# A change to a kernel

A Trainium2 kernel in Tile. Each change is traced through the code before it is run; then its result is given, and at the end why.

## The inputs

From the reference program:

~~~python
kernel_name = 'mk_conv_attn_hybrid_d2_conv_nchw256_1e4387'
~~~

The reference program's inputs, by name, type and shape:

~~~text
x: float32 [4, 256, 64, 64]
L0_conv_w_off: float32 [27, 256, 3, 3]
L0_conv_b_off: float32 [27]
L0_conv_w_conv: float32 [256, 256, 3, 3]
L1_attn_gamma: float32 [256]
L1_attn_beta: float32 [256]
L1_attn_Wq: float32 [256, 256]
L1_attn_Wk: float32 [256, 256]
L1_attn_Wv: float32 [256, 256]
L1_attn_Wg: float32 [256, 256]
L1_attn_bg: float32 [256]
L1_attn_Wo: float32 [256, 256]
L1_attn_bo: float32 [256]
L1_ffn_router_w: float32 [8, 256]
L1_ffn_w1: float32 [8, 256, 256]
L1_ffn_b1: float32 [8, 256]
L1_ffn_w2: float32 [8, 256, 256]
L1_ffn_b2: float32 [8, 256]
~~~

## The kernel

This version passes the check below. Parts that the changes do not touch are left out, as marked.

~~~python
import math
from contextlib import ExitStack
import concourse.bass as bass
import concourse.tile as tile
from concourse import mybir
from concourse.masks import make_identity
from concourse._compat import with_exitstack
F32 = mybir.dt.float32
I32 = mybir.dt.int32
AF = mybir.ActivationFunctionType
ALU = mybir.AluOpType
AX = mybir.AxisListType
PSUM = bass.MemoryType.PSUM
DRAM = bass.MemoryType.DRAM
P = 128
B, C, H, W = 4, 256, 64, 64
HW = H * W
NCH = C // P
# ... lines 19 to 21 left out
QUAD = 32
TH, TW = H + 2, W + 3
HEADS, DHEAD = 8, 32
NE = 8
CR = C + NE
BLK = 512
NT = BLK // P
RB = BLK // W
STEPS = NR * K2
NGB = 10
AHEAD = NGB + 1
LOAD_AHEAD = 6
FIRST = 32
PERIOD = 22
# ... lines 36 to 44 stand in the diff
@with_exitstack
def conv_attn_moe_kernel(
    ctx: ExitStack,
    tc: tile.TileContext,
    x: bass.AP,
    w_off: bass.AP,
    b_off: bass.AP,
    w_conv: bass.AP,
    gamma: bass.AP,
    beta: bass.AP,
    wq: bass.AP,
    wk: bass.AP,
    wv: bass.AP,
    wg: bass.AP,
# ... lines 59 to 67 left out
):
    nc = tc.nc
    V, S, T, G = nc.vector, nc.scalar, nc.tensor, nc.gpsimd
    const = ctx.enter_context(tc.tile_pool(name="const", bufs=1))
    dram = ctx.enter_context(tc.tile_pool(name="dram", bufs=1, space=DRAM))
    ident = const.tile([P, P], F32, name="ident")
# ... lines 74 to 78 left out
    def block_diagonal(pool, name, size, value):
# ... lines 80 to 82 left out
        G.affine_select(
            out=mv, in_=mv, compare_op=ALU.is_ge, fill=0.0, base=0,
            pattern=[[-size, P // size], [0, size]], channel_multiplier=1,
        )
        G.affine_select(
            out=mv, in_=mv, compare_op=ALU.is_ge, fill=0.0, base=size - 1,
            pattern=[[size, P // size], [0, size]], channel_multiplier=-1,
# ... lines 90 to 93 left out
        with nc.allow_non_contiguous_dma(reason="a small vector, one element per partition"):
# ... lines 95 to 103 left out
    def routed(rows, rw, ps_turned, ps_out, pool, name):
        pr = ps_out.tile([P, len(rows), NE], F32, name=f"{name}_pr", tag="om")
        for n, w in enumerate(rows):
            tp = ps_turned.tile([P, C], F32, name=f"{name}_tp{n}", tag="tp")
# ... lines 108 to 119 left out
    def in_turn(ins, others):
        for other in others:
            tc.add_manual_dep(
                ins.ins, other.ins.name,
                mybir.DependencyInfo(mybir.DependencyClass.NoSync, mybir.DependencyReason.DATA),
                reason="order of issue",
# ... lines 126 to 137 left out
    def layernorm(pool, dst, src, name, twice=False):
        st = pool.tile([P, NT, V.BN_STATS_DIM], F32, name=f"{name}_st", tag="ln_st")
# ... lines 140 to 150 left out
    t1 = [
        [dram.tile([P, NT, CR], F32, name=f"t1_{b}_{j}") for j in range(NBLK)]
        for b in range(B)
    ]
    with ExitStack() as actx:
# ... lines 156 to 161 left out
        asm = actx.enter_context(tc.tile_pool(name="a_sm", bufs=5))
        ast = actx.enter_context(tc.tile_pool(name="a_stage", bufs=2))
        ps_tp = actx.enter_context(tc.tile_pool(name="ps_tp", bufs=4, space=PSUM))
        ps_om = actx.enter_context(tc.tile_pool(name="ps_om", bufs=2, space=PSUM))
# ... lines 166 to 181 left out
        for ch in range(NCH):
# ... lines 183 to 197 left out
        for ch in range(NCH):
# ... lines 199 to 223 left out
        def pieces(b):
            out_ = []
            xr = xraw[b]
            st = asm.tile([P, NCH, NBLK, V.BN_STATS_DIM], F32, name=f"gst{b}", tag="gst", bufs=1)
# ... lines 228 to 232 left out
            rs = asm.tile([P, NCH], F32, name=f"rs{b}", tag="grs", bufs=2)
# ... lines 234 to 238 left out
            def group_of(src):
                pm.append(ps_om.tile([P, NCH], F32, name=f"pm{b}_{len(pm)}", tag="om"))
# ... lines 241 to 246 left out
            def shift():
                V.scalar_tensor_tensor(nb, gm, -1.0, rs, ALU.mult, ALU.mult)
# ... lines 249 to 265 left out
            def block(q):
# ... lines 267 to 269 left out
                def norm(ch):
# ... lines 271 to 278 left out
                    S.activation(
                        t["xs"][:, ch, lo - y0 : hi - y0], xrv[:, ch, lo:hi], AF.Identity,
                        bias=nb[:, ch : ch + 1], scale=rs[:, ch : ch + 1],
                    )
                def turn(i):
                    xc = t["xs"][:, :, 1 : RB + 1].rearrange("p ch y x -> p ch (y x)")
                    t["tp"] = ps_tp.tile([P, C], F32, name=f"tpx{b}_{q}_{i}", tag="tp")
# ... lines 286 to 306 left out
                def rows_of(n):
                    if n == 0:
                        t["po"] = ps_om.tile([3 * QUAD, RB, W], F32, name=f"po{b}_{q}", tag="om")
# ... lines 310 to 316 left out
                def shifted(kj):
                    ps = slice(kj * QUAD, (kj + 1) * QUAD)
                    to = slice(max(0, 1 - kj), W - max(0, kj - 1))
# ... lines 320 to 334 left out
                at = n + q * PERIOD
# ... lines 336 to 359 left out
            def placed():
                V.tensor_tensor(
                    tmp("pos", "pos"),
                    om[:, :, : 2 * K2].rearrange("p r (k two) -> p two r k", two=2),
                    grid, ALU.add,
                )
# ... lines 366 to 423 left out
        def corner0(n):
            b, r, k = split(n)
            ss[n] = asm.tile([P, C], F32, name=f"s{n}", tag="s")
            first = S.activation(
# ... lines 428 to 443 left out
            tps[n] = ps_tp.tile([P, C], F32, name=f"tps{n}", tag="tp")
# ... lines 445 to 484 left out
        order = {nc.vector.engine, nc.scalar.engine, nc.tensor.engine, nc.gpsimd.engine}
        with tc.manual_schedule(engines=order):
            total = B * STEPS
# ... lines 488 to 494 left out
            for n in range(total + 2):
                b, at = divmod(n + LOAD_AHEAD, STEPS)
# ... lines 497 to 508 left out
                if 0 < n <= total:
# ... lines 510 to 512 left out
                for fn in todo.pop(n, ()):
                    fn()
                if n % 2 == 0 and n + NGB < total:
                    g = gather(n + NGB)
                    tc.add_manual_dep(
                        g.ins, last_corner[n + 1].ins.name,
                        mybir.DependencyInfo(
                            mybir.DependencyClass.Sync, mybir.DependencyReason.DATA
                        ),
                        reason="the next gather's buffer",
# ... lines 523 to 532 stand in the diff
        return state[b][j].rearrange("p (t c) -> p t c", c=C)
    def transpose_in(psum_pool, src, name):
        for ch in range(NCH):
            tp = psum_pool.tile([P, BLK], F32, name=f"{name}_{ch}", tag="tp")
            for i in range(NT):
                T.transpose(
                    tp[:, i * P : (i + 1) * P], src[:, i, ch * P : (ch + 1) * P], ident
                )
            yield ch, tp
    att_pool = ctx.enter_context(tc.tile_pool(name="att", bufs=1))
    att = att_pool.tile([P, NCH, B, B], F32, name="att")
    def project(psum_pool, w, src, ch, name):
        ps = psum_pool.tile([P, BLK], F32, name=name, tag="mm")
        for ci in range(NCH):
            T.matmul(
# ... lines 548 to 551 left out
    route_pool = ctx.enter_context(tc.tile_pool(name="route", bufs=1))
    wctx = ctx.enter_context(ExitStack())
    dw = wctx.enter_context(tc.tile_pool(name="d_w", bufs=1))
    wv_sb = load_weight(dw, wv, "wv_sb")
    wg_sb = load_weight(dw, wg, "wg_sb")
    rw_sb = load_weight(dw, router_w, "rw_sb")
    wo_sb = dw.tile([P, NCH, CR], F32, name="wo_sb")
    nc.sync.dma_start(wo_sb[:, :, :C], wo.rearrange("(ch p) o -> p ch o", p=P))
# ... lines 560 to 566 stand in the diff
        bs = bctx.enter_context(tc.tile_pool(name="b_s", bufs=2))
        bqk = bctx.enter_context(tc.tile_pool(name="b_qk", bufs=2 * B + 3))
        ps_tp = bctx.enter_context(tc.tile_pool(name="ps_tpb", bufs=3, space=PSUM))
        ps_mm = bctx.enter_context(tc.tile_pool(name="ps_mmb", bufs=4, space=PSUM))
        wq_sb = load_weight(bw, wq, "wq_sb")
        wk_sb = load_weight(bw, wk, "wk_sb")
        with ExitStack() as ectx:
            et = ectx.enter_context(tc.tile_pool(name="e_t", bufs=1))
            ps_e = ectx.enter_context(tc.tile_pool(name="ps_e", bufs=1, space=PSUM))
            routed([wo_sb[:, ch, :] for ch in range(NCH)], rw_sb, ps_tp, ps_e, et, "wo")
            alike = et.tile([P, NCH, P], F32, name="alike")
            V.tensor_copy(alike, bo_c.unsqueeze(2).to_broadcast([P, NCH, P]))
# ... lines 579 to 589 left out
        for j in range(NBLK):
            qs, ks = [], []
            for b in range(B):
                rows = bt.tile([P, NT, CR], F32, name=f"bt{b}_{j}", tag="t")
# ... lines 594 to 620 left out
        pl = ps_mm.tile([P, NCH * B * B], F32, name="pl", tag="mm")
        T.matmul(pl, head_sum, per_ch.rearrange("p ch n -> p (ch n)"), start=True, stop=True)
        rows = NCH * B
        lg = bw.tile([P, rows, B], F32, name="lg")
        V.tensor_scalar(lg, pl.rearrange("p (r t) -> p r t", t=B), ATT_SCALE, None, ALU.mult)
        mx = bw.tile([P, rows], F32, name="mx")
        V.tensor_reduce(mx, lg, AX.X, ALU.max)
        V.tensor_tensor(
            lg, lg, mx.unsqueeze(2).to_broadcast([P, rows, B]), ALU.subtract
        )
        S.activation(lg, lg, AF.Exp)
        V.tensor_reduce(mx, lg, AX.X, ALU.add)
        V.reciprocal(mx, mx)
        V.tensor_tensor(
# ... lines 635 to 642 stand in the diff
    rank = route_pool.tile([P, NE], F32, name="rank")
    V.tensor_copy(rank, rank_i)
    base0_i = route_pool.tile([P, NE], I32, name="base0_i")
    G.iota(base0_i, pattern=[[CAP, NE]], base=0, channel_multiplier=0)
    base0 = route_pool.tile([P, NE], F32, name="base0")
    V.tensor_copy(base0, base0_i)
    earlier = route_pool.tile([P, P], F32, name="earlier")
    G.memset(earlier, 1.0)
    G.affine_select(
        out=earlier, in_=earlier, compare_op=ALU.is_gt, fill=0.0, base=0,
        pattern=[[1, P]], channel_multiplier=-1,
    )
    not_earlier = route_pool.tile([P, P], F32, name="not_earlier")
    V.tensor_tensor(not_earlier, earlier, ones, ALU.subtract)
    same_expert = route_pool.tile([P, NE, NG], F32, name="same_expert")
    G.memset(same_expert, 1.0)
    G.memset(same_expert[:, :, 0:1], 0.0)
    place_i = route_pool.tile([P, NT], I32, name="place_i")
    G.iota(place_i, pattern=[[1, NT]], base=0, channel_multiplier=NT)
# ... lines 662 to 667 stand in the diff
        return ap.unsqueeze(1).to_broadcast([P, NG, NE])
    def first_max(pool, lg, name, which):
        m = pool.tile([P, NG], F32, name=f"m{which}_{name}", tag=f"top_m{which}")
        V.tensor_reduce(m, lg, AX.X, ALU.max)
        oh = pool.tile([P, NG, NE], F32, name=f"oh{which}_{name}", tag=f"top_oh{which}", bufs=1)
        V.tensor_tensor(oh, lg, over_experts(m), ALU.is_equal)
        V.tensor_tensor(oh, oh, over_tiles(rank), ALU.mult)
        mr = pool.tile([P, NG], F32, name=f"mr{which}_{name}", tag=f"top_mr{which}")
# ... lines 676 to 690 stand in the diff
                    os_[j, s_] = bt.tile(
                        [P, NCH, BLK], F32, name=f"mix{s_}_{j}", tag="o", bufs=B
                    )
            pv = pvs[j, t_, ch] = project(
                ps_mm, wv_sb, channel_major(t_, j), ch, f"pv{t_}_{j}_{ch}"
            )
            if t_ == 0:
                for s_ in range(B):
                    S.activation(
                        os_[j, s_][:, ch, :], pv, AF.Copy, scale=att[:, ch, s_, 0:1]
                    )
        def mixed(j, t_, ch, images=range(B)):
            for s_ in images:
                o, a = os_[j, s_][:, ch, :], att[:, ch, s_, t_ : t_ + 1]
                V.scalar_tensor_tensor(o, pvs[j, t_, ch], a, o, ALU.mult, ALU.add)
        def gate(j, b):
            g = gs[j, b] = bt.tile([P, NCH, BLK], F32, name=f"gate{b}_{j}", tag="g")
            for ch in range(NCH):
                S.activation(
                    g[:, ch, :],
                    project(ps_mm, wg_sb, channel_major(b, j), ch, f"pg{b}_{j}_{ch}"),
                    AF.Sigmoid, bias=bg_c[:, ch : ch + 1],
                )
        def residual(j, b):
            for i in range(0, NT, 2):
                t = ts[j, b, i] = bt.tile(
                    [P, 2, CR], F32, name=f"dt{b}_{j}_{i}", tag="t", bufs=4
                )
                nc.sync.dma_start(t, t1[b][j][:, i : i + 2])
                V.tensor_tensor(t, t, bo_sb.unsqueeze(1).to_broadcast([P, 2, CR]), ALU.add)
        def gated(j, b):
            o, g = os_[j, b], gs.pop((j, b))
            for ch in range(NCH):
                V.tensor_tensor(o[:, ch, :], o[:, ch, :], g[:, ch, :], ALU.mult)
        def output(j, b):
            o = os_.pop((j, b))
            for i in range(0, NT, 2):
                po = ps_o.tile([P, 2, BLK], F32, name=f"po{b}_{j}_{i}", tag="po")
                pos_[j, b, i] = po
                for n in range(2):
                    for ch in range(NCH):
                        T.matmul(
                            po[:, n, :CR], o[:, ch, (i + n) * P : (i + n + 1) * P],
# ... lines 734 to 740 stand in the diff
                    bs.tile([P, NG], F32, name=f"{n}{j}", tag=n) for n in ("rstd", "shift")
# ... lines 742 to 758 stand in the diff
                bs, mv[:, :, 1], NT, f"l3_{b}_{j}", into=lns[j][0][:, b * NT : (b + 1) * NT]
            )
            in_turn(issued[-1], scattered)
            scattered.clear()
            lns[j, b] = mv
        def shift(j, b):
            r, nb = (x[:, b * NT : (b + 1) * NT] for x in lns[j])
# ... lines 766 to 781 stand in the diff
        def pick(j):
            r, nb = lns.pop(j)
            lg = ss.pop(j)
            mean = bs.tile([P, NG, NE], F32, name=f"mean{j}", tag="lg", bufs=1)
            V.tensor_tensor(mean, over_tiles(rsum), over_experts(nb), ALU.mult)
            V.tensor_tensor(lg, lg, over_experts(r), ALU.mult)
            V.tensor_tensor(lg, lg, mean, ALU.add)
            m1, oh1, mr1 = first_max(bs, lg, f"{j}", 1)
            V.scalar_tensor_tensor(lg, oh1, -3.0e38, lg, ALU.mult, ALU.add)
            m2, oh2, _ = first_max(bs, lg, f"{j}", 2)
            dl = bs.tile([P, NG], F32, name=f"dl{j}", tag="dl")
            V.tensor_tensor(dl, m1, m2, ALU.subtract)
            S.activation(gates[:, j, 0], dl, AF.Sigmoid)
            S.activation(gates[:, j, 1], dl, AF.Sigmoid, scale=-1.0)
            for b in range(B):
                S.copy(us[j, b][:, :, C + 1], mr1[:, b * NT : (b + 1) * NT])
            c = bs.tile([P, NE, NG], F32, name=f"c{j}", tag="c", bufs=1)
            V.tensor_tensor(c.rearrange("p e n -> p n e"), oh1, oh2, ALU.add)
            upto = bs.tile([P, NE, NG], F32, name=f"upto{j}", tag="upto", bufs=1)
            V.tensor_tensor_scan(
                upto.rearrange("p e n -> p (e n)"),
                same_expert.rearrange("p e n -> p (e n)"),
                c.rearrange("p e n -> p (e n)"), 0.0, ALU.mult, ALU.add,
            )
            picked[j] = c, upto, oh1, oh2
        def count(j):
            c, upto, oh1, oh2 = picked[j]
            pp = ps_s.tile([P, NE * NG + NE], F32, name=f"pp{j}", tag="small")
            of_tiles = pp[:, : NE * NG]
            T.matmul(of_tiles, ones, upto.rearrange("p e n -> p (e n)"), start=True, stop=False)
            T.matmul(
                of_tiles, not_earlier, c.rearrange("p e n -> p (e n)"), start=False, stop=True
            )
            T.matmul(pp[:, NE * NG :], ones, upto[:, :, NG - 1], start=True, stop=True)
            picked[j] = pp, oh1, oh2
        waiting = []
# ... lines 818 to 824 stand in the diff
                ALU.add,
            )
            after = bs.tile([P, NE], F32, name=f"base{j}", tag="base")
            V.tensor_tensor(after, pp[:, NE * NG :], base, ALU.add)
            bases[j] = after
            slots = bs.tile([P, 2, NG], I32, name=f"slots{j}", tag="slots")
            for k, oh in enumerate((oh1, oh2)):
                V.tensor_tensor(oh, oh, pos, ALU.mult)
# ... lines 833 to 844 stand in the diff
                in_turn(s, issued[-1:])
                scattered.append(s)
# ... lines 847 to 879 stand in the diff
            residual(j, 1)
            value(j, 3, 1)
            mixed(j, 2, 1)
            gate(j, 1)
            for b in range(2):
                mixed(j, 3, 0, [b])
                mixed(j, 3, 1, [b])
                gated(j, b)
            output(j, 0)
            gate(j, 2)
            for ch in range(NCH):
                mixed(j, 3, ch, [2, 3])
# ... lines 892 to 901 left out
            scatter(4)
            output(j, 2)
            residual(j, 2)
            gated(j, 3)
            output(j, 3)
            shift(j, 1)
            normed(j, 1)
            added(j, 2)
            stats(j, 2)
            scatter(5)
            residual(j, 3)
            shift(j, 2)
            normed(j, 2)
# ... lines 915 to 1091 stand in the diff
    from concourse.bass_utils import run_bass_kernel_spmd
    a = {n: np.asarray(v) for n, v in inputs.items()}
    laid = {
        "x": a["x"],
        "w_off": a["L0_conv_w_off"].transpose(1, 2, 3, 0).reshape(C, K2, NOFF),
        "b_off": a["L0_conv_b_off"],
        "w_conv": a["L0_conv_w_conv"].transpose(1, 2, 3, 0).reshape(C, K2, C),
# ... lines 1099 to 1115 left out
    for name, v in laid.items():
        v = np.ascontiguousarray(v)
        arrays[f"in_{name}"] = v
        args.append(
            nc.dram_tensor(f"in_{name}", v.shape, mybir.dt.from_np(v.dtype), kind="ExternalInput").ap()
        )
    args.append(nc.dram_tensor("out_0", (B, C, H, W), F32, kind="ExternalOutput").ap())
# ... lines 1123 to 1126 left out
~~~

## The check

Each version is built for the chip and then run in the instruction-level simulator with its race detector on. The run must end, and the outputs must be finite and agree with the reference within bounds. A version can fail by a data race, a semaphore race, a deadlock, NaN or inf, wrong values, a read of memory that it has not written, or a refusal by the build. The simulator fills memory that was never written with NaN and refuses most reads of bytes that still belong to an earlier tile. Tile gives a tile its slot at its first write; tiles of one tag take their slots in the order in which the code first writes them, while other ready work may be reordered; a deadlock over slots is found when the kernel is built.

## Change 1, to the kernel above

~~~diff
--- before.py
+++ after.py
@@ -36,9 +36,17 @@
 NBLK = HW // BLK
 GROUP = 8
 EPS = 1e-5
-TOK = B * HW
-CAP = TOK + BLK
-NTILE = (2 * TOK + NE * (BLK - 1)) // BLK
+HALVES = 2
+HB = NBLK // HALVES
+TOK = B * HB * BLK
+TB = 256
+NTB = TB // P
+CAP = TOK + TB
+NTILE = (2 * TOK + NE * (TB - 1)) // TB
+W1ROW = NCH * C + NCH
+WROW = W1ROW + NCH * C + C
+FETCH = 3
+XTS, YS = 5, 4
 NG = B * NT
 ROW = C + 4
 ATT_SCALE = 1.0 / math.sqrt(DHEAD) / math.sqrt(HW)
@@ -523,10 +531,20 @@
                     )
                     gather(n + NGB + 1)
     state_pool = ctx.enter_context(tc.tile_pool(name="state", bufs=1))
+    STATE = BLK * C // P
+    early_state = state_pool.tile([P, HB * B * STATE], F32, name="early_state")
     state = [
-        [state_pool.tile([P, BLK * C // P], F32, name=f"st{b}_{j}") for j in range(NBLK)]
+        [
+            early_state[:, (j * B + b) * STATE : (j * B + b + 1) * STATE] if j < HB
+            else state_pool.tile([P, STATE], F32, name=f"st{b}_{j}")
+            for j in range(NBLK)
+        ]
         for b in range(B)
     ]
+    t2 = {
+        (b, j): dram.tile([P, NT, C], F32, name=f"t2_{b}_{j}")
+        for b in range(B) for j in range(HB)
+    }
     def channel_major(b, j):
         return state[b][j].rearrange("p (ch n) -> p ch n", ch=NCH)
     def token_major(b, j):
@@ -560,7 +578,7 @@
     bo_sb = dw.tile([P, CR], F32, name="bo_sb")
     nc.sync.dma_start(bo_sb[:, :C], bo.partition_broadcast(P))
     bo_c = per_channel(bo, "bo_c")
-    rsum = dw.tile([P, NE], F32, name="rsum")
+    rsum = route_pool.tile([P, NE], F32, name="rsum")
     with ExitStack() as bctx:
         bw = bctx.enter_context(tc.tile_pool(name="b_w", bufs=1))
         bt = bctx.enter_context(tc.tile_pool(name="b_t", bufs=3))
@@ -635,8 +653,8 @@
             att.rearrange("p ch s t -> p (ch s) t"), lg,
             mx.unsqueeze(2).to_broadcast([P, rows, B]), ALU.mult,
         )
-    xs_rows = dram.tile([NE * CAP + BLK, ROW], F32, name="xs_rows")
-    ys_rows = dram.tile([2 * TOK, C], F32, name="ys_rows")
+    xs_rows = [dram.tile([NE * CAP + TB, ROW], F32, name=f"xs_rows{g}") for g in range(HALVES)]
+    ys_rows = [dram.tile([2 * TOK, C], F32, name=f"ys_rows{g}") for g in range(HALVES)]
     gates = route_pool.tile([P, NBLK, 2, NG], F32, name="gates")
     rank_i = route_pool.tile([P, NE], I32, name="rank_i")
     G.iota(rank_i, pattern=[[-1, NE]], base=NE, channel_multiplier=0)
@@ -662,6 +680,10 @@
     place = route_pool.tile([P, NT, ROW - C], F32, name="place")
     G.memset(place, 0.0)
     V.tensor_copy(place[:, :, 0], place_i)
+    plan_pool = ctx.enter_context(tc.tile_pool(name="plan", bufs=1, side="right"))
+    no_row = plan_pool.tile([P, ROW], F32, name="no_row")
+    G.memset(no_row, 0.0)
+    G.memset(no_row[:, C : C + 1], float(TOK))
     def over_experts(ap):
         return ap.unsqueeze(2).to_broadcast([P, NG, NE])
     def over_tiles(ap):
@@ -676,15 +698,14 @@
         V.tensor_reduce(mr, oh, AX.X, ALU.max)
         V.tensor_tensor(oh, oh, over_experts(mr), ALU.is_equal)
         return m, oh, mr
+    bu = ctx.enter_context(tc.tile_pool(name="d_u", bufs=B + 2, side="right"))
+    bs = ctx.enter_context(tc.tile_pool(name="d_s", bufs=2, side="right"))
+    ps_s = ctx.enter_context(tc.tile_pool(name="ps_sd", bufs=1, space=PSUM))
     with ExitStack() as bctx:
         bt = bctx.enter_context(tc.tile_pool(name="d_t", bufs=2))
-        bu = bctx.enter_context(tc.tile_pool(name="d_u", bufs=B + 2))
-        bs = bctx.enter_context(tc.tile_pool(name="d_s", bufs=2))
         ps_mm = bctx.enter_context(tc.tile_pool(name="ps_mmd", bufs=3, space=PSUM))
         ps_o = bctx.enter_context(tc.tile_pool(name="ps_od", bufs=2, space=PSUM))
-        ps_s = bctx.enter_context(tc.tile_pool(name="ps_sd", bufs=1, space=PSUM))
         ts, gs, os_, pvs, pos_, lns, us, ss, bases = {}, {}, {}, {}, {}, {}, {}, {}, {}
-        bases[-1] = base0
         def value(j, t_, ch):
             if t_ == 0 and ch == 0:
                 for s_ in range(B):
@@ -734,7 +755,7 @@
                             wo_sb[:, ch, :], start=(ch == 0), stop=(ch == NCH - 1),
                         )
         def added(j, b):
-            t2 = token_major(b, j)
+            r = token_major(b, j)
             if b == 0:
                 ss[j] = bs.tile([P, NG, NE], F32, name=f"s{j}", tag="s")
                 lns[j] = tuple(
@@ -742,17 +763,19 @@
                 )
             for i in range(0, NT, 2):
                 po, t = pos_.pop((j, b, i)), ts.pop((j, b, i))
-                V.tensor_tensor(t2[:, i : i + 2, :], po[:, :, :C], t[:, :, :C], ALU.add)
+                V.tensor_tensor(r[:, i : i + 2, :], po[:, :, :C], t[:, :, :C], ALU.add)
                 n = b * NT + i
                 V.tensor_tensor(
                     ss[j][:, n : n + 2, :], po[:, :, C:CR], t[:, :, C:], ALU.add
                 )
+            if j < HB:
+                nc.sync.dma_start(t2[b, j], r)
         def stats(j, b):
-            t2 = token_major(b, j)
+            x_ = token_major(b, j)
             st = bs.tile([P, NT, V.BN_STATS_DIM], F32, name=f"l3st{b}_{j}", tag="ln_st")
             mv = bs.tile([P, NT, V.BN_AGGR_DIM], F32, name=f"l3mv{b}_{j}", tag="ln_mv")
             for i in range(NT):
-                V.bn_stats(st[:, i, :], t2[:, i, :])
+                V.bn_stats(st[:, i, :], x_[:, i, :])
             for i in range(NT):
                 V.bn_aggr(mv[:, i, :], st[:, i, :])
             rstd_of(
@@ -766,16 +789,16 @@
             mv = lns.pop((j, b))
             V.scalar_tensor_tensor(nb, mv[:, :, 0], -1.0, r, ALU.mult, ALU.mult)
         def normed(j, b):
-            t2 = token_major(b, j)
+            x_ = token_major(b, j)
             r, nb = lns[j]
             u = us[j, b] = bu.tile([P, NT, ROW], F32, name=f"u{b}_{j}", tag="u")
             S.activation(
-                u[:, :, C:], place, AF.Copy, bias=float((b * NBLK + j) * BLK)
+                u[:, :, C:], place, AF.Copy, bias=float((b * HB + j % HB) * BLK)
             )
             for i in range(NT):
                 n = b * NT + i
                 S.activation(
-                    u[:, i, :C], t2[:, i, :], AF.Identity,
+                    u[:, i, :C], x_[:, i, :], AF.Identity,
                     bias=nb[:, n : n + 1], scale=r[:, n : n + 1],
                 )
         picked = {}
@@ -818,7 +841,7 @@
         scattered = []
         def placed(j):
             pp, oh1, oh2 = picked.pop(j)
-            base = bases[j - 1]
+            base = bases[j - 1] if j % HB else base0
             pos = bs.tile([P, NG, NE], F32, name=f"pos{j}", tag="lg", bufs=1)
             V.tensor_tensor(
                 pos, pp[:, : NE * NG].rearrange("p (e n) -> p n e", n=NG), over_tiles(base),
@@ -833,12 +856,15 @@
                 row = bs.tile([P, NG], F32, name=f"row{j}_{k}", tag="row")
                 V.tensor_reduce(row, oh, AX.X, ALU.add)
                 V.tensor_copy(slots[:, k], row)
-            waiting.extend((us[j, n // NT], slots, n, k) for n in range(NG) for k in range(2))
+            waiting.extend(
+                (us[j, n // NT], slots, n, k, xs_rows[j // HB])
+                for n in range(NG) for k in range(2)
+            )
         def scatter(most):
             for _ in range(min(most, len(waiting))):
-                u, slots, n, k = waiting.pop(0)
+                u, slots, n, k, rows_ = waiting.pop(0)
                 s = G.indirect_dma_start(
-                    out=xs_rows,
+                    out=rows_,
                     out_offset=bass.IndirectOffsetOnAxis(ap=slots[:, k, n : n + 1], axis=0),
                     in_=u[:, n % NT, :], in_offset=None,
                 )
@@ -847,33 +873,26 @@
                 tc.declare_no_dep(s.ins, group="scatter", reason="disjoint rows")
                 tc.add_to_no_dep_group("scatter", s.ins)
         def block(j):
-            now, last = j < NBLK, j > 0
-            if now:
-                value(j, 0, 0)
-                value(j, 0, 1)
-                value(j, 1, 0)
-                value(j, 1, 1)
-                residual(j, 0)
+            last = j > 0
+            value(j, 0, 0)
+            value(j, 0, 1)
+            value(j, 1, 0)
+            value(j, 1, 1)
+            residual(j, 0)
             if last:
                 shift(j - 1, 3)
                 normed(j - 1, 3)
-            if now:
-                gate(j, 0)
+            gate(j, 0)
             if last:
                 pick(j - 1)
-            if now:
-                value(j, 2, 0)
-                mixed(j, 1, 0)
+            value(j, 2, 0)
+            mixed(j, 1, 0)
             if last:
                 count(j - 1)
-            if now:
-                value(j, 2, 1)
-                mixed(j, 1, 1)
+            value(j, 2, 1)
+            mixed(j, 1, 1)
             if last:
                 placed(j - 1)
-            if not now:
-                scatter(len(waiting))
-                return
             scatter(14)
             value(j, 3, 0)
             mixed(j, 2, 0)
@@ -915,177 +934,304 @@
             added(j, 3)
             stats(j, 3)
             scatter(len(waiting))
+        plans = {}
+        def plan(g):
+            base = bases[(g + 1) * HB - 1]
+            ends = plan_pool.tile([P, NE], I32, name=f"ends{g}")
+            V.tensor_copy(ends, base)
+            nt = bs.tile([P, NE], I32, name=f"nt{g}", tag="nt", bufs=1)
+            V.tensor_tensor(base, base, base0, ALU.subtract)
+            V.tensor_scalar(base, base, float(TB - 1), None, ALU.add)
+            V.tensor_copy(nt, base)
+            V.tensor_single_scalar(nt, nt, TB.bit_length() - 1, ALU.arith_shift_right)
+            ntf = bs.tile([P, NE], F32, name=f"ntf{g}", tag="ntf", bufs=1)
+            V.tensor_copy(ntf, nt)
+            yield
+            cum = bs.tile([P, NE], F32, name=f"cum{g}", tag="cum", bufs=1)
+            V.tensor_copy(cum[:, 0:1], ntf[:, 0:1])
+            for e in range(1, NE):
+                V.tensor_tensor(
+                    cum[:, e : e + 1], cum[:, e - 1 : e], ntf[:, e : e + 1], ALU.add
+                )
+            yield
+            past = bs.tile([P, NTILE, NE], F32, name=f"past{g}", tag="past", bufs=1)
+            V.tensor_tensor(
+                past, tile_f.unsqueeze(2).to_broadcast([P, NTILE, NE]),
+                cum.unsqueeze(1).to_broadcast([P, NTILE, NE]), ALU.is_ge,
+            )
+            ef = bs.tile([P, NTILE], F32, name=f"ef{g}", tag="ef", bufs=1)
+            V.tensor_reduce(ef, past, AX.X, ALU.add)
+            yield
+            V.tensor_tensor(
+                past, past, ntf.unsqueeze(1).to_broadcast([P, NTILE, NE]), ALU.mult
+            )
+            off = bs.tile([P, NTILE], F32, name=f"off{g}", tag="off", bufs=1)
+            V.tensor_reduce(off, past, AX.X, ALU.add)
+            yield
+            V.tensor_tensor(off, tile_f, off, ALU.subtract)
+            V.tensor_scalar(off, off, float(TB), None, ALU.mult)
+            V.scalar_tensor_tensor(off, ef, float(CAP), off, ALU.mult, ALU.add)
+            V.tensor_scalar(off, off, float(NE * CAP), None, ALU.min)
+            V.tensor_scalar(ef, ef, float(NE - 1), None, ALU.min)
+            tile_row = plan_pool.tile([P, NTILE], I32, name=f"tile_row{g}")
+            V.tensor_copy(tile_row, off)
+            yield
+            tile_e = plan_pool.tile([P, NTILE], I32, name=f"tile_e{g}")
+            V.tensor_copy(tile_e, ef)
+            tile_rank = plan_pool.tile([P, NTILE], F32, name=f"tile_rank{g}")
+            V.tensor_scalar(tile_rank, ef, -1.0, float(NE), ALU.mult, ALU.add)
+            plans[g] = ends, tile_row, tile_e, tile_rank
+        def fill(g):
+            for e in range(-1, NE):
+                end = NE * CAP
+                if e >= 0:
+                    end = nc.sync.value_load(
+                        plans[g][0][0:1, e : e + 1], min_val=e * CAP, max_val=e * CAP + TOK
+                    )
+                s = nc.sync.dma_start(
+                    xs_rows[g][bass.ds(end, TB)].rearrange("(p t) c -> p t c", p=P),
+                    no_row.unsqueeze(1).to_broadcast([P, NTB, ROW]),
+                )
+                tc.declare_no_dep(s.ins, group="scatter", reason="disjoint rows")
+                tc.add_to_no_dep_group("scatter", s.ins)
+                yield
+        tile_i = bs.tile([P, NTILE], I32, name="tile_i", tag="ef", bufs=1)
+        G.iota(tile_i, pattern=[[1, NTILE]], base=0, channel_multiplier=0)
+        tile_f = plan_pool.tile([P, NTILE], F32, name="tile_f")
+        V.tensor_copy(tile_f, tile_i)
+        experts = early_state[:, : NE * WROW].rearrange("p (e w) -> p e w", w=WROW)
+        def experts_in():
+            b1_sb = bs.tile([P, NCH, NE], F32, name="b1_sb", tag="b1", bufs=1)
+            nc.sync.dma_start(b1_sb, b1.rearrange("(ch p) e -> p ch e", p=P))
+            for e in range(NE):
+                for w, at in ((w1, 0), (w2, W1ROW)):
+                    nc.sync.dma_start(
+                        experts[:, e, at : at + NCH * C].rearrange(
+                            "p (ch o) -> p ch o", ch=NCH
+                        ),
+                        w[e].rearrange("(ch p) o -> p ch o", p=P),
+                    )
+                nc.sync.dma_start(
+                    experts[:, e, W1ROW + NCH * C :], b2[e].partition_broadcast(P)
+                )
+            V.tensor_copy(
+                experts[:, :, NCH * C : W1ROW], b1_sb.rearrange("p ch e -> p e ch")
+            )
         order = {nc.vector.engine, nc.scalar.engine, nc.tensor.engine}
-        with tc.manual_schedule(engines=order):
-            for j in range(NBLK + 1):
-                block(j)
-        base = bases[NBLK - 1]
-        ends = route_pool.tile([P, NE], I32, name="ends")
-        V.tensor_copy(ends, base)
-        V.tensor_tensor(base, base, base0, ALU.subtract)
-        nt = route_pool.tile([P, NE], I32, name="nt")
-        V.tensor_scalar(base, base, float(BLK - 1), None, ALU.add)
-        V.tensor_copy(nt, base)
-        V.tensor_single_scalar(nt, nt, BLK.bit_length() - 1, ALU.arith_shift_right)
+        ctx.enter_context(tc.manual_schedule(engines=order))
+        for j in range(NBLK):
+            block(j)
+            if j == HB:
+                for _ in plan(0):
+                    pass
+                for _ in fill(0):
+                    pass
+            if j == HB + 1:
+                experts_in()
     wctx.close()
-    plan = ctx.enter_context(tc.tile_pool(name="plan", bufs=1))
-    no_rows = plan.tile([P, NT, ROW], F32, name="no_rows")
-    G.memset(no_rows, 0.0)
-    V.tensor_scalar(no_rows[:, :, C], place_i, float(TOK), None, ALU.add)
-    ntf = plan.tile([P, NE], F32, name="ntf")
-    V.tensor_copy(ntf, nt)
-    cum = plan.tile([P, NE], F32, name="cum")
-    V.tensor_copy(cum[:, 0:1], ntf[:, 0:1])
-    for e in range(1, NE):
-        V.tensor_tensor(
-            cum[:, e : e + 1], cum[:, e - 1 : e], ntf[:, e : e + 1], ALU.add
+    mctx = ctx.enter_context(ExitStack())
+    mw = mctx.enter_context(tc.tile_pool(name="m_w", bufs=2))
+    mt = mctx.enter_context(tc.tile_pool(name="m_t", bufs=2))
+    ps_tp = ctx.enter_context(tc.tile_pool(name="ps_tpm", bufs=2, space=PSUM))
+    ps_h = ctx.enter_context(tc.tile_pool(name="ps_hm", bufs=2, space=PSUM))
+    ps_y = ctx.enter_context(tc.tile_pool(name="ps_ym", bufs=2, space=PSUM))
+    ps_f = ctx.enter_context(tc.tile_pool(name="ps_fm", bufs=1, space=PSUM))
+    tiles = [(g, q) for g in range(HALVES) for q in range(NTILE)]
+    xts, xTs, places, hTs, which, w1s, w2s = {}, {}, {}, {}, {}, {}, {}
+    def fetch(n):
+        g, q = tiles[n]
+        row = nc.sync.value_load(plans[g][1][0:1, q : q + 1], min_val=0, max_val=NE * CAP)
+        xts[n] = mt.tile([P, NTB, ROW], F32, name=f"xt{n}", tag="xt", bufs=XTS)
+        nc.sync.dma_start(
+            xts[n], xs_rows[g][bass.ds(row, TB)].rearrange("(p t) c -> p t c", p=P)
         )
-    tile_i = plan.tile([P, NTILE], I32, name="tile_i")
-    G.iota(tile_i, pattern=[[1, NTILE]], base=0, channel_multiplier=0)
-    tile_f = plan.tile([P, NTILE], F32, name="tile_f")
-    V.tensor_copy(tile_f, tile_i)
-    past = plan.tile([P, NTILE, NE], F32, name="past")
-    V.tensor_tensor(
-        past, tile_f.unsqueeze(2).to_broadcast([P, NTILE, NE]),
-        cum.unsqueeze(1).to_broadcast([P, NTILE, NE]), ALU.is_ge,
-    )
-    ef = plan.tile([P, NTILE], F32, name="ef")
-    V.tensor_reduce(ef, past, AX.X, ALU.add)
-    V.tensor_tensor(
-        past, past, ntf.unsqueeze(1).to_broadcast([P, NTILE, NE]), ALU.mult
-    )
-    off = plan.tile([P, NTILE], F32, name="off")
-    V.tensor_reduce(off, past, AX.X, ALU.add)
-    V.tensor_tensor(off, tile_f, off, ALU.subtract)
-    V.tensor_scalar(off, off, float(BLK), None, ALU.mult)
-    V.scalar_tensor_tensor(off, ef, float(CAP), off, ALU.mult, ALU.add)
-    V.tensor_scalar(off, off, float(NE * CAP), None, ALU.min)
-    V.tensor_scalar(ef, ef, float(NE - 1), None, ALU.min)
-    tile_row = plan.tile([P, NTILE], I32, name="tile_row")
-    V.tensor_copy(tile_row, off)
-    tile_e = plan.tile([P, NTILE], I32, name="tile_e")
-    V.tensor_copy(tile_e, ef)
-    tile_rank = plan.tile([P, NTILE], F32, name="tile_rank")
-    V.tensor_scalar(tile_rank, ef, -1.0, float(NE), ALU.mult, ALU.add)
-    mw = ctx.enter_context(tc.tile_pool(name="m_w", bufs=3))
-    mt = ctx.enter_context(tc.tile_pool(name="m_t", bufs=3))
-    ps_tp = ctx.enter_context(tc.tile_pool(name="ps_tpm", bufs=3, space=PSUM))
-    ps_h = ctx.enter_context(tc.tile_pool(name="ps_hm", bufs=2, space=PSUM))
-    ps_y = ctx.enter_context(tc.tile_pool(name="ps_ym", bufs=3, space=PSUM))
-    def fetch(q):
-        e = nc.sync.value_load(tile_e[0:1, q : q + 1], min_val=0, max_val=NE - 1)
-        row = nc.sync.value_load(tile_row[0:1, q : q + 1], min_val=0, max_val=NE * CAP)
-        xt = mt.tile([P, NT, ROW], F32, name=f"xt{q}", tag="xt", bufs=4)
-        nc.sync.dma_start(
-            xt, xs_rows[bass.ds(row, BLK)].rearrange("(p t) c -> p t c", p=P)
+    def weights1(n):
+        g, q = tiles[n]
+        which[n] = S.value_load(plans[g][2][0:1, q : q + 1], min_val=0, max_val=NE - 1)
+        w1s[n] = mw.tile([P, W1ROW], F32, name=f"w1_{n}", tag="w1")
+        S.copy(
+            w1s[n], experts[:, bass.ds(which[n], 1), :W1ROW].rearrange("p e w -> p (e w)")
         )
-        w1_sb = mw.tile([P, NCH, C], F32, name=f"w1_{q}", tag="w1")
-        w2_sb = mw.tile([P, NCH, C], F32, name=f"w2_{q}", tag="w2")
-        for w, dst in ((w1, w1_sb), (w2, w2_sb)):
-            nc.sync.dma_start(
-                dst, w[bass.ds(e, 1)].rearrange("e (ch p) o -> p (e ch) o", p=P)
-            )
-        b1_sb = mw.tile([P, NCH, 1], F32, name=f"b1_{q}", tag="b1")
-        with nc.allow_non_contiguous_dma(reason="a small vector, one element per partition"):
-            nc.sync.dma_start(
-                b1_sb, b1.rearrange("(ch p) e -> p ch e", p=P)[:, :, bass.ds(e, 1)]
-            )
-        b2_sb = mw.tile([P, C], F32, name=f"b2_{q}", tag="b2")
-        nc.sync.dma_start(b2_sb, b2[bass.ds(e, 1)].to_broadcast([P, C]))
-        return xt, w1_sb, w2_sb, b1_sb, b2_sb
-    xTs, places = {}, {}
-    def turned_in(q):
-        xt = fetched[q][0]
-        xT = xTs[q] = mt.tile([P, NCH, BLK], F32, name=f"xT{q}", tag="xT", bufs=2)
-        for ch, tp in transpose_in(ps_tp, xt, f"tpx{q}"):
-            V.tensor_copy(xT[:, ch, :], tp)
-        second = mt.tile([P, NT], F32, name=f"second{q}", tag="second")
+    def weights2(n):
+        w2s[n] = mw.tile([P, WROW - W1ROW], F32, name=f"w2_{n}", tag="w2")
+        S.copy(
+            w2s[n],
+            experts[:, bass.ds(which.pop(n), 1), W1ROW:].rearrange("p e w -> p (e w)"),
+        )
+    def turned_in(n):
+        g, q = tiles[n]
+        xt = xts[n]
+        tp = ps_tp.tile([P, NCH, TB], F32, name=f"tpx{n}", tag="tp")
+        for ch in range(NCH):
+            for i in range(NTB):
+                T.transpose(
+                    tp[:, ch, i * P : (i + 1) * P], xt[:, i, ch * P : (ch + 1) * P], ident
+                )
+        xTs[n] = mt.tile([P, NCH, TB], F32, name=f"xT{n}", tag="xT")
+        V.tensor_copy(xTs[n], tp)
+        second = mt.tile([P, NTB], F32, name=f"second{n}", tag="second")
         V.tensor_scalar(
-            second, xt[:, :, C + 1], tile_rank[:, q : q + 1], float(TOK),
+            second, xt[:, :, C + 1], plans[g][3][:, q : q + 1], float(TOK),
             ALU.not_equal, ALU.mult,
         )
-        to = places[q] = mt.tile([P, NT], I32, name=f"to{q}", tag="to", bufs=8)
-        V.tensor_tensor(to, second, xt[:, :, C], ALU.add)
-    def expert(q):
-        xt, w1_sb, w2_sb, b1_sb, b2_sb = fetched[q]
-        xT = xTs.pop(q)
-        hT = mt.tile([P, NCH, BLK], F32, name=f"hT{q}", tag="hT", bufs=2)
+        places[n] = mt.tile([P, NTB], I32, name=f"to{n}", tag="to", bufs=8)
+        V.tensor_tensor(places[n], second, xt[:, :, C], ALU.add)
+    def hidden(n):
+        w, xT = w1s.pop(n), xTs.pop(n)
+        w1_sb = w[:, : NCH * C].rearrange("p (ch o) -> p ch o", ch=NCH)
+        hTs[n] = mt.tile([P, NCH, TB], F32, name=f"hT{n}", tag="hT")
+        ph = ps_h.tile([P, NCH, TB], F32, name=f"ph{n}", tag="h")
         for f in range(NCH):
-            ph = ps_h.tile([P, BLK], F32, name=f"ph{q}_{f}", tag="h")
             for ch in range(NCH):
                 T.matmul(
-                    ph, w1_sb[:, ch, f * P : (f + 1) * P], xT[:, ch, :],
+                    ph[:, f], w1_sb[:, ch, f * P : (f + 1) * P], xT[:, ch, :],
                     start=(ch == 0), stop=(ch == NCH - 1),
                 )
-            S.activation(hT[:, f, :], ph, AF.Gelu, bias=b1_sb[:, f])
-        if q + 1 < NTILE:
-            turned_in(q + 1)
-        y = mt.tile([P, NT, C], F32, name=f"y{q}", tag="y", bufs=4)
-        for i in range(0, NT, 2):
-            py = ps_y.tile([P, 2, C], F32, name=f"py{q}_{i}", tag="y")
-            for n in range(2):
-                for f in range(NCH):
-                    T.matmul(
-                        py[:, n, :], hT[:, f, (i + n) * P : (i + n + 1) * P],
-                        w2_sb[:, f, :], start=(f == 0), stop=(f == NCH - 1),
-                    )
-            V.tensor_tensor(
-                y[:, i : i + 2, :], py, b2_sb.unsqueeze(1).to_broadcast([P, 2, C]), ALU.add
-            )
-            V.tensor_tensor(
-                y[:, i : i + 2, :], y[:, i : i + 2, :], xt[:, i : i + 2, :C], ALU.add
-            )
-        to = places.pop(q)
-        for i in range(NT):
+            S.activation(
+                hTs[n][:, f, :], ph[:, f], AF.Gelu,
+                bias=w[:, NCH * C + f : NCH * C + f + 1],
+            )
+    def result(n):
+        g, q = tiles[n]
+        w, hT, xt = w2s.pop(n), hTs.pop(n), xts.pop(n)
+        w2_sb = w[:, : NCH * C].rearrange("p (ch o) -> p ch o", ch=NCH)
+        py = ps_y.tile([P, NTB, C], F32, name=f"py{n}", tag="y")
+        for i in range(NTB):
+            for f in range(NCH):
+                T.matmul(
+                    py[:, i, :], hT[:, f, i * P : (i + 1) * P], w2_sb[:, f, :],
+                    start=(f == 0), stop=(f == NCH - 1),
+                )
+        y = mt.tile([P, NTB, C], F32, name=f"y{n}", tag="y", bufs=YS)
+        V.tensor_tensor(
+            y, py, w[:, NCH * C :].unsqueeze(1).to_broadcast([P, NTB, C]), ALU.add
+        )
+        V.tensor_tensor(y, y, xt[:, :, :C], ALU.add)
+        to = places.pop(n)
+        for i in range(NTB):
             s = G.indirect_dma_start(
-                out=ys_rows,
+                out=ys_rows[g],
                 out_offset=bass.IndirectOffsetOnAxis(ap=to[:, i : i + 1], axis=0),
                 in_=y[:, i, :], in_offset=None,
                 bounds_check=2 * TOK - 1, oob_is_err=False,
             )
-            tc.declare_no_dep(s.ins, group="results", reason="disjoint rows")
-            tc.add_to_no_dep_group("results", s.ins)
-    for e in range(NE + 1):
-        end = NE * CAP
-        if e < NE:
-            end = nc.sync.value_load(
-                ends[0:1, e : e + 1], min_val=e * CAP, max_val=e * CAP + TOK
-            )
-        s = nc.sync.dma_start(
-            xs_rows[bass.ds(end, BLK)].rearrange("(p t) c -> p t c", p=P), no_rows
-        )
-        tc.declare_no_dep(s.ins, group="scatter", reason="disjoint rows")
-        tc.add_to_no_dep_group("scatter", s.ins)
-    order = {nc.vector.engine, nc.scalar.engine, nc.tensor.engine, nc.sync.engine}
-    with tc.manual_schedule(engines=order):
-        fetched = [fetch(q) for q in range(2)]
+            tc.declare_no_dep(s.ins, group=f"results {g}", reason="disjoint rows")
+            tc.add_to_no_dep_group(f"results {g}", s.ins)
+    yks, rs, oTs, ends_pool = {}, {}, {}, []
+    spare = NE * WROW
+    HALF = 2 * C
+    def spare_buffer(i, size):
+        return early_state[:, spare + i * HALF : spare + i * HALF + size]
+    def ends_at(g, n):
+        jb, i = divmod(n, 2)
+        return *divmod(jb, B), 2 * i
+    def results(g, n):
+        j, b, i = ends_at(g, n)
+        yv = ys_rows[g].rearrange("(k b j p t) c -> k b j p t c", k=2, b=B, j=HB, p=P)
+        for k in range(2):
+            if g == 0:
+                yk = spare_buffer(2 * (n % 2) + k, HALF)
+            else:
+                yk = ends_pool[0].tile([P, HALF], F32, name=f"yk{n}_{k}", tag="yk")
+            yks[g, n, k] = yk.rearrange("p (t c) -> p t c", c=C)
+            nc.sync.dma_start(yks[g, n, k], yv[k, b, j][:, i : i + 2])
+        if g == 0:
+            rs[g, n] = spare_buffer(4 + n % 2, HALF).rearrange("p (t c) -> p t c", c=C)
+            nc.sync.dma_start(rs[g, n], t2[b, j][:, i : i + 2])
+        else:
+            rs[g, n] = token_major(b, g * HB + j)[:, i : i + 2]
+    def weighed(g, n, k):
+        j, b, i = ends_at(g, n)
+        r, yk = rs[g, n], yks.pop((g, n, k))
+        for t in range(2):
+            m = b * NT + i + t
+            V.scalar_tensor_tensor(
+                r[:, t, :], yk[:, t, :], gates[:, g * HB + j, k, m : m + 1], r[:, t, :],
+                ALU.mult, ALU.add,
+            )
+    def leaving(g, n):
+        j, b, i = ends_at(g, n)
+        if i == 0:
+            if g == 0:
+                oT = spare_buffer(6, 2 * HALF)
+            else:
+                oT = ends_pool[0].tile([P, 2 * HALF], F32, name=f"oT{n}", tag="oT", bufs=3)
+            oTs[g] = oT.rearrange("p (ch n) -> p ch n", ch=NCH)
+        r = rs.pop((g, n))
+        tp = (ps_f if g == 0 else ps_tp).tile([P, NCH, 2 * P], F32, name=f"tpo{g}_{n}", tag="tp")
+        for ch in range(NCH):
+            for t in range(2):
+                T.transpose(
+                    tp[:, ch, t * P : (t + 1) * P], r[:, t, ch * P : (ch + 1) * P], ident
+                )
+        S.copy(oTs[g][:, :, i * P : (i + 2) * P], tp)
+    def stored(g, n):
+        j, b, i = ends_at(g, n)
+        if i:
+            first = (g * HB + j) * BLK
+            nc.sync.dma_start(
+                out[b].rearrange("(ch p) h w -> p ch (h w)", p=P)[:, :, first : first + BLK],
+                oTs[g],
+            )
+    last = NBLK - 1
+    planning, filling = plan(1), fill(1)
+    between = {}
+    def at(n, fn):
+        between.setdefault(n, []).append(fn)
+    at(0, lambda: (shift(last, 3), normed(last, 3)))
+    at(2, lambda: pick(last))
+    at(3, lambda: count(last))
+    at(4, lambda: placed(last))
+    for n in range(6):
+        at(6 + n, lambda: next(planning, None))
+    for n in range(NE + 1):
+        at(40 + n, lambda: next(filling, None))
+    PIECES = 2 * HB * B
+    for n in range(PIECES):
+        when = NTILE + 4 + 2 * n
+        at(when, lambda n=n: results(0, n))
+        at(when + 2, lambda n=n: (weighed(0, n, 0), weighed(0, n, 1)))
+        at(when + 3, lambda n=n: leaving(0, n))
+        at(when + 4, lambda n=n: stored(0, n))
+    with tc.manual_schedule(engines={nc.sync.engine, nc.gpsimd.engine}):
+        total = len(tiles)
+        for n in range(FETCH):
+            fetch(n)
+        weights1(0)
         turned_in(0)
-        for q in range(NTILE):
-            if q + 2 < NTILE:
-                fetched.append(fetch(q + 2))
-            expert(q)
-    yv = ys_rows.rearrange("(k b j p t) c -> k b j p t c", k=2, b=B, j=NBLK, p=P)
-    for j in range(NBLK):
-        for b in range(B):
-            r = token_major(b, j)
-            for k in range(2):
-                yk = mt.tile([P, NT, C], F32, name=f"yk{b}_{j}_{k}", tag="y", bufs=4)
-                nc.sync.dma_start(yk, yv[k, b, j])
-                for i in range(NT):
-                    n = b * NT + i
-                    V.scalar_tensor_tensor(
-                        r[:, i, :], yk[:, i, :], gates[:, j, k, n : n + 1], r[:, i, :],
-                        ALU.mult, ALU.add,
-                    )
-            oT = mt.tile([P, NCH, BLK], F32, name=f"oT{b}_{j}", tag="hT", bufs=2)
-            for ch, tp in transpose_in(ps_tp, r, f"tpo{b}_{j}"):
-                S.copy(oT[:, ch, :], tp)
-            nc.sync.dma_start(
-                out[b].rearrange("(ch p) h w -> p ch (h w)", p=P)[
-                    :, :, j * BLK : (j + 1) * BLK
-                ],
-                oT,
-            )
+        weights1(1)
+        turned_in(1)
+        hidden(0)
+        weights2(0)
+        for n in range(total):
+            if n + FETCH < total:
+                fetch(n + FETCH)
+            if n + 2 < total:
+                turned_in(n + 2)
+            if n + 1 < total:
+                hidden(n + 1)
+                weights2(n + 1)
+            if n + 2 < total:
+                weights1(n + 2)
+            result(n)
+            for fn in between.pop(n, ()):
+                fn()
+            scatter(1)
+        assert not waiting
+        for n in sorted(between):
+            for fn in between[n]:
+                fn()
+        mctx.close()
+        ends_pool.append(ctx.enter_context(tc.tile_pool(name="ends", bufs=10)))
+        for n in range(-4, PIECES + 1):
+            if n + 4 < PIECES:
+                results(1, n + 4)
+            if 0 <= n < PIECES:
+                weighed(1, n, 0)
+                weighed(1, n, 1)
+                leaving(1, n)
+            if n > 0:
+                stored(1, n - 1)
 def kernel(**inputs):
     import numpy as np
     import concourse.bacc as bacc
~~~

### Trace

1. Hunks in order, no judgement.
   - Constants: HALVES=2, HB=4, TOK=4·4·512=8192, TB=256, NTB=2, CAP=8448, NTILE=(16384+2040)//256=71, W1ROW=514, WROW=1282.
   - State: 16 of 32 blocks become slices of `early_state` [P, 16384]; DRAM tiles `t2` appear.
   - `rsum` moves to `route_pool`; `xs_rows`, `ys_rows` become one per half.
   - `plan_pool`, `bu`, `bs` go to the right side and, with `ps_s`, outlive the mixing phase.
   - `added` stores `t2`; `normed`, `placed`, `scatter` become half-aware; `block` loses its ninth trip.
   - New `plan`, `fill`, `experts_in`, a 142-tile expert loop, and an output stage per half.

2. PSUM banks. Mixing: `ps_mm` 3, `ps_o` 2 tiles of 2·512 fp32 = 4 banks, `ps_s` 1, total 8. Expert loop: `ps_s` 1, `ps_tp` 2, `ps_h` 2, `ps_y` 2, `ps_f` 1, total 8. Each new tile is 512 fp32, exactly one bank.

3. Do two accumulation groups in one bank spoil each other? `ph[:, 0]` runs both `ch` matmuls before `ph[:, 1]` starts, and `py` likewise. The PSUM page of the Trainium skill says a starting matmul clears bits and leaves data, so a finished half survives. The Gelu read of `ph[:, 0]` and the write of `ph[:, 1]` share a bank, and Tile orders that pair within a tile.

4. Does `early_state` get overwritten while needed? `experts_in()` follows `block(5)`. The last readers of blocks 0 to 3 are `normed(3, 3)` in `block(4)` and the stores `nc.sync.dma_start(t2[b, j], r)`. Both precede it in the code, and where they read bytes that it overwrites, Tile orders the overwrite after them. The contents for half 0 come back from `t2`, written for every b and j<4.

5. Do experts and spare buffers overlap? Experts end at 8·1282=10256. Spare buffers 0 to 5 take 512 floats each; buffer 6 takes 1024 and ends at 10256+4096=14352, below 16384. Row layout: w1 at 0..511, b1 at 512..513, w2 at 514..1025, b2 at 1026..1281. `hidden` takes its bias at 512+f; `result` takes b2 from 512 of a row starting at 514. These agree.

6. The last block without a ninth trip. Removed work: shift, normed, pick, count, placed and scatter for block 7. All but scatter return through `at(0)` to `at(4)`. `placed(7)` adds 16·2=32 entries; `scatter(1)` runs each trip from trip 4, so they end at trip 35. `assert not waiting` holds. `wctx.close()` comes before them, but `rsum` has moved out of `dw`, and `place`, `rank`, `not_earlier`, `same_expert` are in `route_pool`. Where `ones` is allocated is left out.

7. Plan and fill. `plan` has five yields, so six `next` calls at trips 6 to 11 finish it and set `plans[1]`. `fill` has nine bodies, run at trips 40 to 48. The first half-1 fetch is tile 71, at trip 68. Scatters and fills therefore all precede it.
   For half 0, `placed(3)` and its scatters finish in `block(4)`; then come `plan(0)` and `fill(0)`. Altering `bases[3]` in place harms nothing, since `placed(4)` takes `base0`.

8. Can a fill hit real rows, or a fetch unwritten rows? Expert e ends at most at e·8448+8192; adding 256 gives exactly (e+1)·8448. A 256-row tile passes its expert's end by less than 256, all filled. Unused tiles read at NE·CAP, filled by `e = -1`; the tensor has NE·CAP+256 rows. A filler row holds TOK and rank 0; every tile rank is at least 1, so its place is TOK+TOK=16384, above the bound 16383, and is dropped.

9. Token numbers: `(b * HB + j % HB) * BLK` plus p·4+t matches the view `"(k b j p t) c"` with j=4. Every token has both k rows written in its own `ys_rows[g]`.

10. Slots in the expert loop. Trip n fetches n+3 into the slot of n−2, whose `result` is a trip or more earlier: five slots suffice. xT n+2 replaces xT n, read by `hidden(n)` on the trip before. w1 n+2 replaces w1 n; w2 n+1 replaces w2 n−1, read by `result(n-1)`; hT behaves alike. `which[n+1]` is set before `weights2(n+1)` pops it. On the last trip, 141, guards skip tiles 142 and up. No slot waits on a release coded later.

11. Half-0 output: piece n loads at 75+2n, is weighed at 77+2n, leaves at 78+2n, is stored at 79+2n. All half-0 results are issued by trip 70. Piece n+2 reuses buffers at 79+2n, after both readers. For the single `oT`: piece 1 is stored at 81, piece 2 writes at 82. Middle piece 16 loads at 107; piece 31 loads at 137 and is stored at 141, the last trip.

12. Races through DRAM: a fetch is outside the `scatter` group, so it waits for the group's members; `results 0` and `results 1` are separate groups on separate tensors. `t2` is a tracked DRAM tile.

13. SBUF in mixing, bytes per partition. State 131072; `bu` 6·4160=24960; `bt` 16384+8192+8448=33024; `dw` near 7350; `bs` near 8300 with `past` 2272; `plan_pool` near 3150; route near 2800; `att` 128. The sum is about 210800, against about 212992. The constants are partly left out (`ident` is 512), as are temporaries of `rstd_of`. Does it fit? About 2 KiB is left for them; the total cannot be closed exactly.
    Expert loop: the left pools hold 10400+8192+64+256+8192+4160+6144=37408, and the total is near 209000, which leaves more room. `ends` needs 20480+12288=32768 after `mctx.close()`, less than what was freed.

14. Operands: `S.copy` from a register-held offset reads SBUF along the free axis, and partitions still come from dim 0. The merge of a size-1 `e` with `w` keeps one element step. Transposes read fp32 and write fp32. GpSimd touches no PSUM.

15. Pools and order: left closes `bt` then `dw`, last opened first; the right-side pools do not block them. `manual_schedule` is nested for sync and GpSimd over an outer one for three engines; all dependencies point backwards in code order, so either reading of the nesting gives no cycle.

16. Weighing: no fault follows from the printed lines. The riskiest access is the overwrite of `early_state` by `experts_in`, closed by its place after `block(5)` and the `t2` copy in `added`. The remaining doubt is the narrow mixing-phase space in step 13, which would be a build refusal. The forecast is a pass.

Verdict before the run: it passes the check (chance of passing: 77 in 100).

### Result

The version read memory that it had not written, or went out of bounds.

~~~text
RuntimeError: Attempt to read data for sbuf tensor oT2_34543 (id: 4625) accessed memory that's potentially conflicting with
  - y138_34375 (line 1105, id: 4598)
  - y140_34455 (line 1105, id: 4608)
~~~

## Trying a fix

The message says that a read of `oT2` met bytes that still belong to `y138` and `y140`, tiles of the closed pool `m_t`; `oT2` comes from `ends`. In the last loop, trip n = 2 runs `leaving(1, 2)`, where i is 0: it sets `oTs[1]` to `oT2` and fills columns 0 to 255 of each `ch`. The same trip then runs `stored(1, 1)`, which reads `oTs[1]`: all of `oT2`, not the finished `oT0`. Columns 256 to 511 are unwritten. The change set this off with `stored(1, n - 1)` after `leaving(1, n)`. A repair must have a finished block stored from its own tile. Swapping the two steps does so; keys per block would too, with more edits. Half 0 stores on the trip before the next rebinding.

~~~diff
--- before.py
+++ after.py
@@ -1227,10 +1227,10 @@
             if n + 4 < PIECES:
                 results(1, n + 4)
+            if n > 0:
+                stored(1, n - 1)
             if 0 <= n < PIECES:
                 weighed(1, n, 0)
                 weighed(1, n, 1)
                 leaving(1, n)
-            if n > 0:
-                stored(1, n - 1)
 def kernel(**inputs):
     import numpy as np
~~~

On trip 2 `stored(1, 1)` now reads `oT0`, both halves written on trips 0 and 1; the last trip, 32, stores piece 31. The sync queue keeps its order, `results` and then `stored`, and three `oT` slots remain enough. No memory is added. The remaining risk is a wrong value or a race that the early stop hid, most likely in the half-0 output or in the token and rank numbers, which agree on recounting. A pass is likely. Chance of passing: 90 in 100.

The patched version passed the check.

The run confirms that storing before the rebinding closes the fault, and shows no second one behind it; the patched version was not run on a chip. The patch cures the fault: `oT0` and its successors are now stored whole. It adds no wait and gives up no part of the change, since the sync queue still issues `results` and then `stored`. The printed lines show no other place to mend.

## Why change 1 failed

The deciding rule is the one stated under the check: the simulator refuses a read of bytes that still belong to an earlier tile. Before the change each trip made, filled and stored its own `oT` under a local name, so no later tile could take its place.

A chip would be harmed by the code alone. Fifteen of the sixteen half-1 stores name the next block's tile; only `stored(1, 31)`, on trip 32, names its own.

The trace in hindsight. No step ran `for n in range(-4, PIECES + 1)` by hand. Step 11 traced only half 0, "For the single `oT`: piece 1 is stored at 81, piece 2 writes at 82", which is right. Half 1 has the opposite order, and no step traced it.

Step 13 visited the `ends` pool for bytes only, and step 16's "no fault follows from the printed lines" is false and rested on that gap. Running trips 1 and 2 with `oTs[g]` as a single entry per half would have shown it, from printed lines alone. The space doubt in step 13 did not decide this run: the build got as far as the simulator, and the patched version, with the same pools, passed. The counts of 32 entries ending at trip 35 and of piece 31 stored at trip 141 hold on recount.

To carry over. When a change delays a use of a tile and looks the tile up through a shared name at that later time, run the first trip that rebinds the name and check which tile the use gets and how much of it is written. Do this for each copy of the schedule separately, since one half may order the two calls correctly and the other not.
